# A change to a kernel

A Trainium2 kernel in Tile for eight cores. Each change is traced through the code before it is run; then its result is given, and at the end why.

## The reference

~~~python
import numpy as np
import jax
import jax.numpy as jnp
def _softmax(x, axis=-1):
    return jax.nn.softmax(x, axis=axis)
def _gelu(x):
    return jax.nn.gelu(x, approximate=True)
def _silu(x):
    return jax.nn.silu(x)
def _sigmoid(x):
    return jax.nn.sigmoid(x)
def _layernorm(x, axis=-1, eps=1e-05):
    m = jnp.mean(x, axis=axis, keepdims=True)
    v = jnp.var(x, axis=axis, keepdims=True)
    return (x - m) / jnp.sqrt(v + eps)
def _scatter_add(tgt, idx, src, axis=0):
    return tgt.at[idx].add(src)
def _segment_sum(src, seg, n):
    return jax.ops.segment_sum(src, seg, n)
kernel_name = 'mk_macaron_d1_jaxref_r4_bfa9d4'
def setup_float32(seed: int=0):
    np.random.seed(seed)
    _w = jnp.asarray
    def _L0_attn_setup():
        import math
        import jax, jax.numpy as jnp
        import numpy as np
        A = 256
        H = 16
        HS = A // H
        M = 64
        ITERS = 6
        def split_heads(t):
            B, L, _ = t.shape
            return t.reshape(B, L, H, HS).transpose(0, 2, 1, 3)
        def moore_penrose_pinv(x, num_iter):
            abs_x = jnp.abs(x)
            col = abs_x.sum(axis=-1).max(axis=-1)
            row = abs_x.sum(axis=-2).max(axis=-1)
            z = jnp.swapaxes(x, -1, -2) / (col * row)[..., None, None]
            I = jnp.eye(x.shape[-1], dtype=x.dtype)
            for _ in range(num_iter):
                xz = x @ z
                z = 0.25 * z @ (13.0 * I - xz @ (15.0 * I - xz @ (7.0 * I - xz)))
            return z
        key = jax.random.key(0)
        ks = jax.random.split(key, 6)
        x = jax.random.normal(ks[0], (4, 1024, A), dtype=jnp.float32)
        s = 1.0 / math.sqrt(A)
        Wk = jax.random.normal(ks[1], (A, A), dtype=jnp.float32) * s
        Wq = jax.random.normal(ks[2], (A, A), dtype=jnp.float32) * s
        Wv = jax.random.normal(ks[3], (A, A), dtype=jnp.float32) * s
        Wo = jax.random.normal(ks[4], (A, A), dtype=jnp.float32) * s
        bo = jnp.zeros((A,), dtype=jnp.float32)
        return {'x': x, 'Wk': Wk, 'Wq': Wq, 'Wv': Wv, 'Wo': Wo, 'bo': bo}
    _L0_attn_in = _L0_attn_setup()
    def _L0_ffn_setup():
        import jax, jax.numpy as jnp
        import numpy as np
        B, S, H, F, E = (1, 512, 256, 512, 8)
        def _swiglu(x, wg, wu, wd):
            return jax.nn.silu(x @ wg.T) * (x @ wu.T) @ wd.T
        key = jax.random.key(0)
        ks = jax.random.split(key, 8)
        sc = 1.0 / np.sqrt(H)
        scf = 1.0 / np.sqrt(F)
        return {'hidden_states': jax.random.normal(ks[0], (B, S, H), jnp.float32), 'gate_w': jax.random.normal(ks[1], (E, H), jnp.float32) * sc, 'shared_gate': jax.random.normal(ks[2], (F, H), jnp.float32) * sc, 'shared_up': jax.random.normal(ks[3], (F, H), jnp.float32) * sc, 'shared_down': jax.random.normal(ks[4], (H, F), jnp.float32) * scf, 'r_gate': jax.random.normal(ks[5], (E, F, H), jnp.float32) * sc, 'r_up': jax.random.normal(ks[6], (E, F, H), jnp.float32) * sc, 'r_down': jax.random.normal(ks[7], (E, H, F), jnp.float32) * scf}
    _L0_ffn_in = _L0_ffn_setup()
    _d = {'L0_attn_x': _L0_attn_in['x'], 'L0_attn_Wk': _L0_attn_in['Wk'], 'L0_attn_Wq': _L0_attn_in['Wq'], 'L0_attn_Wv': _L0_attn_in['Wv'], 'L0_attn_Wo': _L0_attn_in['Wo'], 'L0_attn_bo': _L0_attn_in['bo'], 'L0_ffn_gate_w': _L0_ffn_in['gate_w'], 'L0_ffn_shared_gate': _L0_ffn_in['shared_gate'], 'L0_ffn_shared_up': _L0_ffn_in['shared_up'], 'L0_ffn_shared_down': _L0_ffn_in['shared_down'], 'L0_ffn_r_gate': _L0_ffn_in['r_gate'], 'L0_ffn_r_up': _L0_ffn_in['r_up'], 'L0_ffn_r_down': _L0_ffn_in['r_down']}
    _x0 = _d['L0_attn_x']
    _d['L0_attn_x'] = jax.random.normal(jax.random.fold_in(jax.random.key(0), 1), (8, 512, 256), dtype=_x0.dtype)
    del _x0
    return _d
def reference_float32(L0_attn_x, L0_attn_Wk, L0_attn_Wq, L0_attn_Wv, L0_attn_Wo, L0_attn_bo, L0_ffn_gate_w, L0_ffn_shared_gate, L0_ffn_shared_up, L0_ffn_shared_down, L0_ffn_r_gate, L0_ffn_r_up, L0_ffn_r_down):
    def _L0_attn_ref(x, Wk, Wq, Wv, Wo, bo):
        import math
        import jax, jax.numpy as jnp
        import numpy as np
        A = 256
        H = 16
        HS = A // H
        M = 64
        ITERS = 6
        def split_heads(t):
            B, L, _ = t.shape
            return t.reshape(B, L, H, HS).transpose(0, 2, 1, 3)
        def moore_penrose_pinv(x, num_iter):
            abs_x = jnp.abs(x)
            col = abs_x.sum(axis=-1).max(axis=-1)
            row = abs_x.sum(axis=-2).max(axis=-1)
            z = jnp.swapaxes(x, -1, -2) / (col * row)[..., None, None]
            I = jnp.eye(x.shape[-1], dtype=x.dtype)
            for _ in range(num_iter):
                xz = x @ z
                z = 0.25 * z @ (13.0 * I - xz @ (15.0 * I - xz @ (7.0 * I - xz)))
            return z
        B, L, _ = x.shape
        k = split_heads(x @ Wk)
        q = split_heads(x @ Wq)
        v = split_heads(x @ Wv)
        q = q / math.sqrt(HS)
        denom = L // M
        q_l = q.reshape(B, H, M, denom, HS).sum(axis=-2) / denom
        k_l = k.reshape(B, H, M, denom, HS).sum(axis=-2) / denom
        s1 = jax.nn.softmax(jnp.einsum('bhld,bhmd->bhlm', q, k_l), axis=-1)
        s2 = jax.nn.softmax(jnp.einsum('bhmd,bhnd->bhmn', q_l, k_l), axis=-1)
        s3 = jax.nn.softmax(jnp.einsum('bhmd,bhld->bhml', q_l, k), axis=-1)
        z_star = moore_penrose_pinv(s2, ITERS)
        out = s1 @ (z_star @ (s3 @ v))
        out = out.transpose(0, 2, 1, 3).reshape(B, L, A)
        return out @ Wo + bo
    def _L0_ffn_ref(hidden_states, gate_w, shared_gate, shared_up, shared_down, r_gate, r_up, r_down):
        import jax, jax.numpy as jnp
        import numpy as np
        B, S, H, F, E = (1, 512, 256, 512, 8)
        def _swiglu(x, wg, wu, wd):
            return jax.nn.silu(x @ wg.T) * (x @ wu.T) @ wd.T
        b, s, h = hidden_states.shape
        x = hidden_states.reshape(-1, h)
        shared_out = _swiglu(x, shared_gate, shared_up, shared_down)
        logits = x @ gate_w.T
        top_id = jnp.argmax(logits, axis=-1)
        score = jax.nn.sigmoid(jnp.max(logits, axis=-1))
        xs = x * score[:, None]
        def body(acc, ws):
            wg, wu, wd, e = ws
            xe = jnp.where((top_id == e)[:, None], xs, 0.0)
            return (acc + _swiglu(xe, wg, wu, wd), None)
        acc0 = jnp.zeros_like(x)
        routed_out, _ = jax.lax.scan(body, acc0, (r_gate, r_up, r_down, jnp.arange(E)))
        return (shared_out + routed_out).reshape(b, s, h)
    x = L0_attn_x
    x = x + 0.5 * _L0_ffn_ref(_layernorm(x, axis=-1), L0_ffn_gate_w, L0_ffn_shared_gate, L0_ffn_shared_up, L0_ffn_shared_down, L0_ffn_r_gate, L0_ffn_r_up, L0_ffn_r_down)
    x = x + _L0_attn_ref(_layernorm(x, axis=-1), L0_attn_Wk, L0_attn_Wq, L0_attn_Wv, L0_attn_Wo, L0_attn_bo)
    x = x + 0.5 * _L0_ffn_ref(_layernorm(x, axis=-1), L0_ffn_gate_w, L0_ffn_shared_gate, L0_ffn_shared_up, L0_ffn_shared_down, L0_ffn_r_gate, L0_ffn_r_up, L0_ffn_r_down)
    return x
_drawn_inputs = setup_float32
def setup_float32(seed=0):
    import zlib
    import numpy as np
    out = dict(_drawn_inputs(seed))
    spreads = {'L0_attn_bo': (0.0, 0.1)}
    factors = {}
    for name, (base, spread) in spreads.items():
        noise = np.random.default_rng([zlib.crc32(name.encode()), seed]).standard_normal(out[name].shape)
        drawn = base * np.exp(spread * noise) if base else spread * noise
        out[name] = jnp.asarray(drawn.astype(out[name].dtype))
    for name, factor in factors.items():
        out[name] = (out[name] * factor).astype(out[name].dtype)
    return out
def setup_inputs():
    return {k: jnp.asarray(v).astype(jnp.bfloat16) for k, v in setup_float32(0).items()}
def reference(**inputs):
    out = reference_float32(**{k: v.astype(jnp.float32) for k, v in inputs.items()})
    return jax.tree.map(lambda v: v.astype(jnp.bfloat16), out)
~~~

## The kernel

This version passes the check below. Parts that the changes do not touch are left out, as marked.

~~~python
import concourse.bass as bass
import concourse.tile as tile
from concourse import mybir
from concourse.replica_groups import CoreAddress, get_dma_mask_from_physical, logical_to_physical_core_id
BF = mybir.dt.bfloat16
F16 = mybir.dt.float16
F32 = mybir.dt.float32
ALU = mybir.AluOpType
ACTF = mybir.ActivationFunctionType
AX = mybir.AxisListType
ALL = ("core_a", "core_b", "hbm")
def input_shard_spec():
# ... lines 13 to 18 left out
def A(t):
    return t[tuple(slice(None) for _ in t.shape)]
def bc(ap, dim, n):
    shape = list(ap.shape)
    shape[dim] = n
    return ap.broadcast_to(shape)
class K:
    def __init__(self, tc, ins, outs):
# ... lines 27 to 33 stand in the diff
        nc = self.nc
        sb = self.sb
        import numpy as np
        import ml_dtypes
        p = np.arange(128)
        cols = {}
# ... lines 40 to 47 stand in the diff
        ind[row == 0, :64] = -1.0
        ind[row == 1, 64:] = -1.0
        cols["ind"] = ind
        cols["pool16"] = (p[:, None] // 8 == np.arange(16)[None]) * 0.125
        half = (p[:, None] // 64 == np.arange(2)[None]).astype(float)
        cols["bones"] = np.repeat(half, 64, axis=1)
        cols["b32"] = np.repeat(half, 16, axis=1)
        def table(cols, npdt, dt, nm, eng):
            data = np.concatenate(list(cols.values()), axis=1).astype(npdt)
            t = sb([data.shape[0], data.shape[1]], dt, nm)
            eng.dma_start(out=t[:], in_=A(nc.inline_tensor(data, name="tab_" + nm)))
            o = 0
            for k, v in cols.items():
                setattr(self, k, t[:, o:o + v.shape[1]])
                o += v.shape[1]
        table({"idb": cols.pop("idb")}, ml_dtypes.bfloat16, BF, "cid", nc.sync)
        def later():
            fc = {}
            fc["sid"] = p[:, None] + 128.0 * np.arange(8)[None]
            fc["rev8"] = np.tile(8.0 - np.arange(8)[None], (128, 4))
            fc["mask2"] = (p[:, None] % 32 // 16 == np.arange(2)[None]).astype(float)
            fc["hm"] = half
# ... lines 70 to 77 stand in the diff
            table(hc, np.float16, F16, "cf16", nc.sync)
        self.eps = sb([128, 1], F32, "eps")
        nc.vector.memset(self.eps[:], 1e-5)
        self.ones = sb([128, 128], BF, "ones")
        nc.vector.memset(self.ones[:], 1.0)
        self.nones = sb([128, 128], BF, "nones")
# ... lines 84 to 87 left out
    def copy(self, eng, out, in_):
        if eng == "a":
            self.nc.scalar.copy(out, in_)
        else:
            self.nc.vector.tensor_copy(out, in_)
    def wpiece(self, pieces, out, nat, tag="ps"):
        nc = self.nc
        for i0 in range(0, len(pieces), 4):
            part = pieces[i0:i0 + 4]
            n = len(part) * 128
            pt = self.ps([128, n], BF, tag)
            for i, (m, a, j) in enumerate(part):
                nc.tensor.transpose(pt[:, i * 128:(i + 1) * 128], nat[m][:, a, j * 128:(j + 1) * 128], self.idb[:])
            self.copy("da"[i0 // 4 % 2], out[:, i0 * 128:i0 * 128 + n], pt[:])
    def layernorm(self, x, nm, engs):
# ... lines 103 to 112 left out
        nc.scalar.activation(ln[:], mv[:, :, 1], ACTF.Ln, bias=self.eps[:])
        nc.scalar.activation(rs[:], ln[:], ACTF.Exp, scale=-0.5)
        if "a" in engs:
            nc.vector.scalar_tensor_tensor(nmr[:], mv[:, :, 0], -1.0, rs[:], ALU.mult, ALU.mult)
        hi = self.sb([128, 4, 256], BF, nm + "hi")
        for c in range(4):
            if engs[c] == "a":
                nc.scalar.activation(hi[:, c, :], x[c], ACTF.Identity, scale=rs[:, c:c + 1], bias=nmr[:, c:c + 1])
            else:
                nc.vector.tensor_scalar(hi[:, c, :], x[c], mv[:, c, 0:1], rs[:, c:c + 1], ALU.subtract, ALU.mult)
        return hi, rs
    def split(self, src, nm, shape, tags=(None, None)):
        hi, lo = self.sb(shape, BF, nm + "_h", tag=tags[0]), self.sb(shape, BF, nm + "_l", tag=tags[1])
        self.nc.vector.tensor_copy(A(hi), src)
        self.nc.vector.tensor_tensor(A(lo), src, A(hi), ALU.subtract)
        return hi, lo
    def gate_weights(self, gw):
        nc, sb = self.nc, self.sb
        sm = sb([8, 1], F32, "gsm")
        nc.vector.reduce_sum(sm[:], gw[:], AX.X)
        nc.vector.tensor_scalar(sm[:], sm[:], 1.0 / 256, None, ALU.mult)
        gc = sb([8, 256], F32, "gc")
        nc.vector.tensor_scalar(gc[:], gw[:], sm[:], None, ALU.subtract)
# ... lines 136 to 138 left out
        for k in range(2):
            for h in range(2):
                nc.tensor.transpose(gp[:, k, h, :], parts[k][:, h * 128:(h + 1) * 128], self.idb[0:8, 0:8])
        nc.vector.tensor_copy(self.gwT[:], gp[:])
    def logits1(self, xT):
        lg = self.ps([128, 4, 8], tag="pv")
        for c in range(4):
            for k in range(4):
                self.nc.tensor.matmul(lg[:, c, :], xT[:, k % 2, c * 128:(c + 1) * 128], self.gwT[:, k // 2, k % 2, :], start=(k == 0), stop=(k == 3))
        return lg
    def wo_gate(self):
        nc, sb = self.nc, self.sb
        tp = self.ps([128, 2, 256], BF)
        for h in range(2):
            for d in range(2):
                nc.tensor.transpose(tp[:, h, d * 128:(d + 1) * 128], self.wo[:, d, h * 128:(h + 1) * 128], self.idb[:])
        woT = sb([128, 2, 256], BF, "woT")
        nc.scalar.copy(woT[:], tp[:])
        bp = self.ps([128, 2, 2], BF)
        for h in range(2):
            nc.tensor.transpose(bp[:, h, 0:1], self.bo[0:1, h * 128:(h + 1) * 128], self.idb[0:1, 0:1])
        boT = sb([128, 2], BF, "boT")
        nc.vector.tensor_copy(boT[:], bp[:, :, 0])
        gp = self.ps([128, 2, 8])
        for d in range(2):
            for k in range(4):
                nc.tensor.matmul(gp[:, d, :], woT[:, k % 2, d * 128:(d + 1) * 128], self.gwT[:, k // 2, k % 2, :], start=(k == 0), stop=(k == 3))
        self.wog = self.split(gp[:], "wog", [128, 2, 8])
        gb = self.ps([1, 8])
        for k in range(4):
            nc.tensor.matmul(gb[:], boT[:, k % 2:k % 2 + 1], self.gwT[:, k // 2, k % 2, :], start=(k == 0), stop=(k == 3))
        self.bog = self.split(gb[:], "bog", [1, 8])
# ... lines 171 to 182 left out
        lg = self.ps([128, 4, 8], tag="pv")
# ... lines 184 to 192 left out
    def xtrans(self, xn, out, engs):
        nc = self.nc
        for h in range(2):
            pt = self.ps([128, 512], BF)
# ... lines 197 to 207 left out
    def ffn(self, x, xs, nm, two_phase, logits, engs):
        nc, tc = self.nc, self.tc
        sb, ps = self.sb, self.ps
        PE = mybir.EngineType.PE
        with tc.manual_schedule(engines={PE}):
# ... lines 213 to 218 left out
            with tc.high_priority():
                mx = sb([128, 4], F32, "mx")
                nc.vector.reduce_max(mx[:], lg[:], AX.X)
                eq = sb([128, 4, 8], F32, "eq")
                nc.vector.tensor_tensor(eq[:], lg[:], bc(mx[:].unsqueeze(2), 2, 8), ALU.is_ge)
                nc.vector.tensor_mul(eq[:], eq[:], self.rev8[:])
                mc = sb([128, 4], F32, "mc")
                nc.vector.reduce_max(mc[:], eq[:], AX.X)
                oh = sb([128, 4, 8], BF, "oh")
                nc.vector.tensor_tensor(oh[:], eq[:], bc(mc[:].unsqueeze(2), 2, 8), ALU.is_equal)
                sc = sb([128, 4], F32, "sc")
                nc.vector.tensor_tensor(sc[:], mx[:], rs[:], ALU.mult)
                ex = nc.scalar.activation(sc[:], sc[:], ACTF.Exp, scale=-1.0)
# ... lines 232 to 238 left out
            with tc.high_priority():
# ... lines 240 to 247 left out
                nc.vector.reduce_sum(rank[:], t[:], AX.X)
                slot = sb([128, 4], F32, "slot")
                nc.vector.tensor_scalar(slot[:], mc[:], -128.0, 1024.0, ALU.mult, ALU.add)
# ... lines 251 to 253 left out
                nc.vector.scalar_tensor_tensor(slot[:], ov[:], 4096.0, slot[:], ALU.mult, ALU.add)
            hT = sb([128, 2, 512], BF, "fhT")
            with tc.high_priority():
                self.xtrans(hi, hT, "ad" if two_phase else "aa")
            P = sb([128, 4, 1024], BF, "P", tag="big1")
            for c in range(4):
                nc.vector.tensor_scalar(P[:, c, :], self.iotas[:], slot[:, c:c + 1], sc[:, c:c + 1], ALU.is_equal, ALU.mult)
            dg = sb([128, 4, 128], F16, "dg")
            for c in range(4):
                nc.vector.tensor_scalar(dg[:, c, :], self.idh[:], slot[:, c:c + 1], None, ALU.mult)
            ovs = sb([128, 1], F32, "ovs")
            nc.vector.reduce_sum(ovs[:], ov[:], AX.X)
# ... lines 266 to 275 left out
            def shared_act(f, gu):
                sg = self.sbuf2.tile([128, 512], BF, name=f"ssg{f}{nm}", tag="ssg")
                with tc.issue_after(pre.ins):
                    nc.scalar.activation(sg[:], gu[0][:], ACTF.Silu)
                nc.vector.scalar_tensor_tensor(sh[:, f, :], gu[1][:], 0.5, sg[:], ALU.mult, ALU.mult)
# ... lines 281 to 290 left out
            nc.scalar.copy(srow[:], srow_p[:])
# ... lines 292 to 295 left out
            PT = sb([128, 8, 512], BF, "PT", tag="big2")
            xsT = sb([128, 2, 1024], BF, "xsT")
            for hf in range(2):
                for h in range(2):
# ... lines 300 to 302 left out
                    self.copy("da"[h], xsT[:, h, hf * 512:(hf + 1) * 512], pp[:])
            ye = sb([128, 8, 256], BF, "ye")
            he = sb([128, 8, 512], BF, "he")
            sg = sb([128, 8, 512], BF, "sg")
            def W(e):
                return (self.wall[0][:, e, :], self.wall[1][:, e, :])
            def gu(p_, base, fn, e, fs):
                for i, f in enumerate(fs):
                    for h in range(2):
                        nc.tensor.matmul(p_[:, i * 128:(i + 1) * 128], fn(W(e), h, f), xsT[:, h, e * 128:(e + 1) * 128], start=(h == 0), stop=(h == 1))
            def silu(e, g_):
                with tc.issue_after(pre.ins):
# ... lines 315 to 326 stand in the diff
                    silu(e, g_)
                    u_ = ps([128, 384])
                    gu(u_, 0, self.wu, e, range(3))
                    nc.vector.tensor_mul(he[:, e, :384], u_[:], sg[:, e, :384])
                for e in range(9):
                    if e < 8:
# ... lines 333 to 343 left out
                        u_ = ps([128, 512])
                        gu(u_, 0, self.wu, e, range(4))
                        nc.vector.tensor_mul(he[:, e, :], u_[:], sg[:, e, :])
                    if e:
                        down(e - 1)
            if two_phase:
# ... lines 350 to 356 stand in the diff
                    nc.tensor.matmul(y_, sh[:, f, c * 128:(c + 1) * 128], self.wd(self.shw, f), start=(f == 0), stop=False)
                for e in range(8):
                    nc.tensor.matmul(y_, PT[:, e, c * 128:(c + 1) * 128], ye[:, e, :], start=False, stop=(e == 7 and not two_phase))
                if two_phase:
                    nc.tensor.matmul(y_, self.idb[:], x[:, c, :], start=False, stop=True)
                else:
                    nc.vector.tensor_add(self.xo[:, c, :], y_, x[:, c, :])
        return fin
    def overflow(self, ovi, ov, oh, sc, hi, x, pre, nm, restore):
        nc, tc = self.nc, self.tc
        sb, ps = self.sb, self.ps
        cnt = nc.values_load(ovi[0:1, 0:1], min_val=0, max_val=512)
        with tc.If(cnt > 0), tc.manual_schedule(engines={mybir.EngineType.Activation}):
            nc.scalar.preload_act_table_set("silu_and_others")
            xs = sb([128, 4, 256], BF, "ovxs")
            for c in range(4):
                nc.vector.tensor_scalar(xs[:, c, :], hi[:, c, :], sc[:, c:c + 1], None, ALU.mult)
            xT = sb([128, 2, 512], BF, "ovxT")
            self.xtrans(xs, xT, "da")
            m = sb([128, 4, 8], F32, "ovm")
            nc.vector.tensor_tensor(m[:], oh[:], bc(ov[:].unsqueeze(2), 2, 8), ALU.mult)
            nc.vector.tensor_scalar(m[:], m[:], 0.5, None, ALU.mult)
            with tc.For_i(0, 8) as e:
                W = [w[:, bass.ds(e, 1), :].rearrange("p a f -> p (a f)") for w in self.wall]
# ... lines 381 to 383 left out
                for f in range(4):
                    g_, u_ = ps([128, 512]), ps([128, 512])
                    for h in range(2):
                        nc.tensor.matmul(g_[:], self.wg(W, h, f), xT[:, h, :], start=(h == 0), stop=(h == 1))
                    for h in range(2):
                        nc.tensor.matmul(u_[:], self.wu(W, h, f), xT[:, h, :], start=(h == 0), stop=(h == 1))
                    s_ = sb([128, 512], BF, "ovs_")
# ... lines 391 to 397 stand in the diff
            if restore:
                nc.scalar.preload_act_table_set("natural_log_exp_and_others")
    def attn(self, x1p):
        nc, tc = self.nc, self.tc
        sb, ps = self.sb, self.ps
# ... lines 403 to 416 stand in the diff
                        nc.tensor.matmul(dst[:, d, :], w[:, h, d * 128:(d + 1) * 128], xlT[:, h, :], start=(h == 0), stop=(h == 1))
            QL = sb([128, 2, 2, 64], BF, "QL")
            KL = sb([128, 2, 2, 64], BF, "KL")
            for par in range(2):
# ... lines 421 to 428 stand in the diff
                    nc.tensor.matmul(l2[g][:, d, :], QL[r, d], klT[r, d, :], start=True, stop=True)
            m2 = [sb([128, 4], F32, f"m2{G}") for G in range(2)]
            e2 = [sb([128, 4, 64], F32, f"e2{G}") for G in range(2)]
            r2 = [sb([128, 4], F32, f"r2{G}") for G in range(2)]
            for G in range(2):
                for gl in range(2):
                    nc.vector.reduce_max(m2[G][:, 2 * gl:2 * gl + 2], l2[2 * G + gl][:], AX.X, negate=True)
            for i in range(4):
                nc.scalar.activation(e2[0][:, i, :], l2[i // 2][:, i % 2, :], ACTF.Exp, bias=m2[0][:, i:i + 1], accum_out=r2[0][:, i:i + 1])
            for gl in range(2):
                i = slice(2 * gl, 2 * gl + 2)
                nc.vector.tensor_tensor(e2[1][:, i, :], l2[2 + gl][:], bc(m2[1][:, i].unsqueeze(2), 2, 64), ALU.add)
            nc.scalar.activation(e2[1][:], e2[1][:], ACTF.Exp)
            for G in range(2):
# ... lines 443 to 518 stand in the diff
            xnT = sb([128, 2, 512], BF, "fhT")
            for h in range(2):
                pt = ps([128, 512], BF)
                for c in range(4):
                    nc.tensor.transpose(pt[:, c * 128:(c + 1) * 128], xn[:, c, h * 128:(h + 1) * 128], self.idb[:])
                self.copy("ad"[h], xnT[:, h, :], pt[:])
                yield
# ... lines 526 to 532 stand in the diff
                    nc.tensor.matmul(p_[:], w[:, h, d * 128:(d + 1) * 128], xnT[:, h, :], start=(h == 0), stop=(h == 1))
                nc.scalar.mul(dst[:, d, :], p_[:], scale)
            v = sb([128, 4, 8, 33], BF, "v")
            nc.gpsimd.memset(v[:, :, :, 32:33], 1.0)
            def s3max(d):
                bank = [ps([128, 512]) for g in range(4)]
                for g in range(4):
                    r = slice(32 * g, 32 * g + 32)
                    nc.tensor.matmul(bank[g][:], QL[r, d], kT[r, d, :], start=True, stop=True)
                for g in range(4):
                    nc.vector.reduce_max(self.m3[:, d, g, 0:1], bank[g][:], AX.X)
            def s1max(d):
                bank = [ps([128, 4, 2, 64]) for g in range(4)]
                for c in range(4):
                    for g in range(4):
                        r = slice(32 * g, 32 * g + 32)
# ... lines 549 to 587 stand in the diff
                        r = slice(32 * g, 32 * g + 32)
                        nc.tensor.matmul(bank[g][:, c, :], self.nones[r, :], m3T[r, d, :], start=True, stop=False)
                    for g in range(4):
                        r = slice(32 * g, 32 * g + 32)
# ... lines 592 to 598 stand in the diff
                    nc.tensor.matmul(wp[:, p, :], E3[:, c, p, :], v[:, c, p, :], start=(c == 0), stop=(c == 3))
                if p == 3:
                    yield
            rw = sb([128, 8, 1], F32, "rw")
            nc.vector.reciprocal(rw[:], wp[:, :, 32:33])
            Wst = sb([128, 8, 16], BF, "Wst")
            for par in range(2):
                r = slice(par * 64, par * 64 + 64)
# ... lines 607 to 647 stand in the diff
        fill = filler()
        for it in range(6):
            run = [steps(G, it) for G in range(2)]
            for s_ in range(3):
                for G in range(2):
                    with tc.high_priority():
                        next(run[G])
# ... lines 655 to 661 stand in the diff
        with tc.high_priority():
            Mb = self.Mb
            mp = ps([128, 8, 16], tag="pv")
            for G in range(2):
                for i in range(4):
# ... lines 667 to 673 stand in the diff
            num = [ps([128, 512], tag="pv") for d in range(2)]
            for d in range(2):
                for g in range(4):
                    nc.tensor.matmul(num[d][g * 32:(g + 1) * 32, :], Mb[:, d * 4 + g], T["E1"][:, d * 4 + g, :], start=True, stop=True)
            for hf in range(2):
                t = slice(hf * 256, hf * 256 + 256)
                for d in range(2):
                    nc.vector.tensor_mul(oT[:, d, t], num[d][:, t], T["rden"][:, d, t])
            for c in range(4):
                for d in range(2):
                    nc.tensor.matmul(xp[c][:], oT[:, d, c * 128:(c + 1) * 128], self.wo[:, d, :], start=False, stop=(d == 1))
        return xp, oT
    def run(self):
        tc, nc, ins = self.tc, self.nc, self.ins
        self.n = 0
        groups = [list(range(8))]
        with tc.sbuf_pool(name="sbuf", bufs=1) as self.sbuf, tc.sbuf_pool(name="sbuf2", bufs=2) as self.sbuf2, \
                tc.psum_pool(name="psum", bufs=4) as self.psum:
# ... lines 692 to 696 left out
            def load(d, pre, k, a, eng, key):
                i = ("gate", "up", "down").index(k) + (3 if d is shn else 0)
                d[k] = every[:, i].rearrange("p c f -> p (c f)").rearrange("p (a f) -> p a f", a=a)
                eng.dma_start(out=d[k], in_=A(ins[key]).flatten().rearrange("(a p f) -> p a f", a=a, p=128))
# ... lines 701 to 704 left out
            nc.sync.dma_start(out=x[:], in_=A(ins["L0_attn_x"]).flatten().rearrange("(c p f) -> p c f", c=4, p=128))
# ... lines 706 to 711 left out
            for k in ("q", "k", "v", "o"):
                t = sb([128, 2, 256], BF, "w" + k)
                setattr(self, "w" + k, t)
                nc.sync.dma_start(out=t[:], in_=A(ins["L0_attn_W" + k]).flatten().rearrange("(a p f) -> p a f", a=2, p=128))
            self.bo = sb([128, 256], BF, "bo")
            nc.gpsimd.memset(self.bo[:], 0.0)
            nc.sync.dma_start(out=self.bo[0:1, :], in_=A(ins["L0_attn_bo"]).unsqueeze(0))
# ... lines 719 to 724 stand in the diff
            wown = [sb([128, n], BF, f"wown{i}") for i, n in enumerate((1792, 1280))]
            self.wall = [sb([128, 8, n], BF, f"wall{i}") for i, n in enumerate((1792, 1280))]
            self.shw = [sb([128, n], BF, f"shw{i}") for i, n in enumerate((1792, 1280))]
            pa = [("gate", a, j) for j in range(2) for a in range(4)] + [("up", a, j) for j in range(2) for a in range(3)]
            pb = [("up", 3, j) for j in range(2)] + [("down", a, j) for j in range(4) for a in range(2)]
            PE = mybir.EngineType.PE
            with tc.manual_schedule(engines={PE}):
                self.wpiece(pa, wown[0], own)
                self.wpiece(pb, wown[1], own)
                with tc.collective(replica_groups=groups, shared_outs=[self.wall[0][:], self.wall[1][:]], sems=2) as cc:
                    for i in range(2):
                        cc.remote_dma_broadcast_einops(self.wall[i][:], wown[i][:], remote_sem=cc.sems[i], repeat="R p f -> S p R f")
                    for i in range(2):
                        cc.wait_inc(cc.sems[i], 16, acquire=[self.wall[i][:]])
                xT = sb([128, 2, 512], BF, "xT")
                self.xtrans(x, xT, "da")
# ... lines 741 to 745 left out
            x1p = self.ffn(x, [x[:, c, :] for c in range(4)], "f1", True, lambda: self.logits1(xT), "dddd")
            x2p, oT = self.attn(x1p)
            x2 = sb([128, 4, 256], F32, "x2")
            self.ffn(x2, [t[:] for t in x2p], "f2", False, lambda: self.logits2(oT), "dada")
            self.send(every, self.xo, groups)
    def send(self, every, xo, groups):
        tc, nc = self.tc, self.nc
        out = self.outs[0]
        with tc.collective(replica_groups=groups, shared_outs=[every[:]], sems=4) as cc:
            for arm in tc.SwitchCoreId([mybir.EngineType.Pool]):
                r = arm.logical % 8
                base = arm.logical - r
                if r == 0:
# ... lines 759 to 761 left out
                    for c in range(4):
                        cc.wait_inc(cc.sems[c], n, acquire=[every[:, :, c, :]])
                    cc.wait_entry_barrier(synchronizes=[every[:]])
                else:
                    pid, rid, mask = self.route(arm, r, 0)
                    for c in range(4):
                        cc.remote_dma(every[:, r, c, :], xo[:, c, :], remote_sem=cc.sems[c], pid=pid, routing_id=rid, dma_engine_mask=mask)
# ... lines 769 to 779 left out
~~~

## The check

Each version is built for the chip and then run in the instruction-level simulator with its race detector on. The run must end, and the outputs must be finite and agree with the reference within bounds. A version can fail by a data race, a semaphore race, a deadlock, NaN or inf, wrong values, a read of memory that it has not written, or a refusal by the build. The simulator fills memory that was never written with NaN and refuses most reads of bytes that still belong to an earlier tile. Tile gives a tile its slot at its first write; tiles of one tag take their slots in the order in which the code first writes them, while other ready work may be reordered; a deadlock over slots is found when the kernel is built.

## Change 1, to the kernel above

~~~diff
--- before.py
+++ after.py
@@ -27,7 +27,7 @@
         self.tc, self.nc, self.ins, self.outs = tc, tc.nc, ins, outs
     def ps(self, shape, dt=F32, tag="ps"):
         self.n += 1
-        return self.psum.tile(shape, dt, name=f"{tag}{self.n}", tag=tag, bufs={"ps": 6, "pv": 2}[tag])
+        return self.psum.tile(shape, dt, name=f"{tag}{self.n}", tag=tag, bufs={"ps": 4, "pv": 2, "pw": 2}[tag])
     def sb(self, shape, dt, name, tag=None):
         return self.sbuf.tile(shape, dt, name=name, tag=tag or name)
     def consts(self):
@@ -40,8 +40,7 @@
         cols["idb"] = np.eye(128)
         cols["U"] = (p[:, None] < p[None, :]).astype(float)
         cols["ist"] = (p[:, None] % 64 == np.arange(64)[None]).astype(float)
-        for k, f in (("i13", 13.0),):
-            cols[k] = np.tile(cols["ist"] * f, (1, 4))
+        cols["i13"] = -13.0 * cols["ist"]
         cols["i7"] = -7.0 * cols.pop("ist")
         row = np.arange(128) % 32
         ind = np.zeros((128, 128))
@@ -70,8 +69,6 @@
             table(fc, np.float32, F32, "cf32", nc.sync)
             self.rev8 = self.rev8.rearrange("p (a b) -> p a b", a=4)
             table(cols, ml_dtypes.bfloat16, BF, "cbf", nc.sync)
-            for k in ("i13",):
-                setattr(self, k, getattr(self, k).rearrange("p (a b) -> p a b", a=4))
             self.bones = self.bones.rearrange("p (a b) -> p a b", a=2)
             self.b32 = self.b32.rearrange("p (a b) -> p a b", a=2)
             hc = {"idh": np.eye(128), "iotas": np.tile(np.arange(1024.0)[None], (128, 1))}
@@ -315,12 +312,13 @@
                     nc.scalar.activation(sg[:, e, :], g_[:], ACTF.Silu)
             last = [None]
             def down(e):
-                y_ = ps([128, 256])
+                y_ = ps([128, 256], tag="pw")
                 for f in range(4):
                     nc.tensor.matmul(y_[:], he[:, e, f * 128:(f + 1) * 128], self.wd(W(e), f), start=(f == 0), stop=(f == 3))
                 last[0] = nc.scalar.copy(ye[:, e, :], y_[:])
                 nc.vector.tensor_scalar(PT[:, e, :], srow[:], self.sid[:, e:e + 1], 0.5, ALU.is_equal, ALU.mult)
             if two_phase:
+                self.wo_gate()
                 for e in range(8):
                     g_ = ps([128, 512])
                     gu(g_, 0, self.wg, e, range(4))
@@ -350,7 +348,7 @@
                 with tc.issue_after(last[0].ins):
                     nc.scalar.preload_act_table_set("natural_log_exp_and_others")
             self.overflow(ovi, ov, oh, sc, hi, x, pre, nm, two_phase)
-            fin = [ps([128, 256], tag="pv" if c < 2 else "ps")[:] for c in range(4)]
+            fin = [ps([128, 256])[:] for c in range(4)]
             for c in range(4):
                 y_ = fin[c]
                 for f in range(4):
@@ -391,7 +389,7 @@
                     nc.scalar.activation(s_[:], g_[:], ACTF.Silu)
                     nc.vector.tensor_mul(h_[:, f, :], u_[:], s_[:])
                 for c in range(4):
-                    y_ = ps([128, 256])
+                    y_ = ps([128, 256], tag="pw")
                     for f in range(4):
                         nc.tensor.matmul(y_[:], h_[:, f, c * 128:(c + 1) * 128], self.wd(W, f), start=(f == 0), stop=(f == 3))
                     nc.vector.scalar_tensor_tensor(x[:, c, :], y_[:], me[:, c, :], x[:, c, :], ALU.mult, ALU.add)
@@ -403,14 +401,14 @@
         with tc.high_priority():
             xn, _ = self.layernorm(x1p, "a", "dada")
         with tc.high_priority():
-            xlp = ps([128, 2, 64])
+            xlp = ps([128, 2, 64], tag="pv")
             for h in range(2):
                 for c in range(4):
                     nc.tensor.matmul(xlp[:, h, c * 16:(c + 1) * 16], xn[:, c, h * 128:(h + 1) * 128], self.pool16[:], start=True, stop=True)
             xlT = sb([128, 2, 64], BF, "xlT")
             nc.vector.tensor_copy(xlT[:], xlp[:])
-            qlp = ps([128, 2, 64])
-            klp = ps([128, 2, 64])
+            qlp = ps([128, 2, 64], tag="pw")
+            klp = ps([128, 2, 64], tag="pw")
             for dst, w in ((qlp, self.wq), (klp, self.wk)):
                 for d in range(2):
                     for h in range(2):
@@ -421,8 +419,8 @@
                 nc.vector.tensor_scalar(QL[:, :, par, :], qlp[:], self.mask2[:, par:par + 1], 0.25, ALU.mult, ALU.mult)
             klT = sb([128, 2, 64], BF, "klT")
             nc.scalar.copy(klT[:], klp[:])
-            X, XT, cc = [], [], []
-            l2 = [ps([128, 2, 64]) for g in range(4)]
+            X, XT, XX, cc = [], [], [], []
+            l2 = [ps([128, 2, 64], tag="pv" if g % 2 else "pw") for g in range(4)]
             for d in range(2):
                 for g in range(4):
                     r = slice(32 * g, 32 * g + 32)
@@ -443,76 +441,79 @@
                 if G:
                     nc.vector.reduce_sum(r2[1][:], e2[1][:], AX.X)
                 nc.vector.reciprocal(r2[G][:], r2[G][:])
-                Xd = sb([128, 4, 64], BF, f"X{G}")
-                nc.vector.tensor_tensor(Xd[:], e2[G][:], bc(r2[G][:].unsqueeze(2), 2, 64), ALU.mult)
-                X.append(Xd)
+                XX.append(self.zy[G][1])
+                X.append(XX[G][:, 4:8])
+                nc.vector.tensor_tensor(X[G], e2[G][:], bc(r2[G][:].unsqueeze(2), 2, 64), ALU.mult)
             for G in range(2):
-                xt = ps([128, 4, 64], BF)
+                xt = ps([128, 4, 64], BF, tag="pw")
                 for i in range(4):
                     for par in range(2):
                         r = slice(par * 64, par * 64 + 64)
                         nc.tensor.transpose(xt[r, i, :], X[G][r, i, :], self.idb[r, r])
-                XTd = sb([128, 4, 64], BF, f"XT{G}")
-                nc.scalar.copy(XTd[:], xt[:])
-                XT.append(XTd)
+                XT.append(XX[G][:, 0:4])
+                nc.scalar.copy(XT[G], xt[:])
             for G in range(2):
-                cs = ps([128, 4, 64])
-                nc.tensor.matmul(cs[:], self.bones[:], X[G][:], start=True, stop=True)
+                cs = ps([128, 4, 64], tag="pv")
+                nc.tensor.matmul(cs[:], self.bones[:], X[G], start=True, stop=True)
                 cm = sb([128, 4], F32, f"cm{G}")
                 nc.vector.reduce_max(cm[:], cs[:], AX.X)
                 nc.vector.reciprocal(cm[:], cm[:])
                 cc.append(bc(cm[:].unsqueeze(2), 2, 64))
         x1h = sb([128, 4, 256], BF, "x1h", tag="sh")
         x1l = sb([128, 4, 256], BF, "x1l", tag="xsT")
-        for c in range(4):
-            nc.scalar.copy(x1h[:, c, :], x1p[c])
-            nc.vector.tensor_tensor(x1l[:, c, :], x1p[c], x1h[:, c, :], ALU.subtract)
+        x1f = sb([128, 4, 256], F32, "x1f", tag="x2")
+        for c in range(4):
+            nc.scalar.copy(x1f[:, c, :], x1p[c])
+            nc.gpsimd.tensor_copy(x1h[:, c, :], x1f[:, c, :])
+            nc.gpsimd.tensor_tensor(x1l[:, c, :], x1f[:, c, :], x1h[:, c, :], ALU.subtract)
         def mm(out, l, rr, start=True, stop=True):
             for i in range(4):
                 for par in range(2):
                     r = slice(par * 64, par * 64 + 64)
-                    nc.tensor.matmul(out[r, i, :], l[r, i, :], rr[r, i, :], start=start, stop=stop)
-        y, z = list(X), list(XT)
-        def mm2(out, l0, r0, l1, r1):
-            for i in range(4):
-                for j, (l, rr) in enumerate(((l0, r0), (l1, r1))):
-                    for par in range(2):
-                        r = slice(par * 64, par * 64 + 64)
-                        lh = l[r, i, :] if len(l.shape) == 3 else l[r, :]
-                        nc.tensor.matmul(out[r, i, :], lh, rr[r, i, :], start=(j == 0), stop=(j == 1))
+                    nc.tensor.matmul(out[r, i, :], l[r, i, :], rr[r, i, :], start=start, stop=stop and (start or i == 3))
+        def diag(out, k, rr):
+            for par in range(2):
+                r = slice(par * 64, par * 64 + 64)
+                nc.tensor.matmul(out[r], k[r], rr[r], start=True, stop=False)
+        zy = list(XX)
         def steps(G, it):
             def tl(nm, n=1):
                 return self.sbuf2.tile([128, n * 4, 64], BF, name=f"{nm}{G}_{it}", tag=f"{nm}{G}")
-            STT, TT = nc.vector.scalar_tensor_tensor, nc.vector.tensor_tensor
-            Am, H, AV, zy = tl("A"), tl("H"), tl("AV", 2), tl("zy", 2)
+            last = it == 5
+            Am, H, AV, new = tl("A"), tl("H"), tl("AV", 2), self.zy[G][it % 2]
+            z, y = zy[G][:, 0:4], zy[G][:, 4:8]
             a = ps([128, 4, 64], tag="pv")
-            mm(a, XT[G], z[G])
+            mm(a, XT[G], z)
             if it == 0:
-                TT(Am[:], a[:], cc[G], ALU.mult)
+                nc.vector.tensor_tensor(Am[:], a[:], cc[G], ALU.mult)
             else:
                 nc.scalar.copy(Am[:], a[:])
-            STT(H[:], Am[:], 15.0, self.i13[:], ALU.mult, ALU.subtract)
-            yield
-            b = ps([128, 8, 64], tag="pv")
-            mm(b[:, 0:4], Am, Am)
-            mm2(b[:, 4:8], self.i7, y[G], Am, y[G])
+            nc.vector.tensor_scalar(H[:], Am[:], 15.0, None, ALU.mult)
+            yield
+            b = ps([128, 8, 64], tag="pw")
+            diag(b, self.i7, zy[G][:, 4:12])
+            mm(b[:, 4:8], Am, Am, start=False, stop=False)
+            mm(b[:, 0:4], Am, y, start=False)
             nc.scalar.copy(AV[:], b[:])
-            A2, V = AV[:, 0:4], AV[:, 4:8]
-            yield
-            b = ps([128, 8, 64], tag="pv")
-            if it < 5:
-                mm2(b[:, 0:4], V, A2, y[G], H)
-            mm2(b[:, 4:8], A2, V, H, y[G])
+            V, A2 = AV[:, 0:4], AV[:, 4:8]
+            yield
+            c = ps([128, 8, 64], tag="pv")
+            j = 4 if last else 0
+            diag(c[:, j:], self.i13, zy[G][:, j:8])
+            if not last:
+                mm(c[:, 0:4], y, H, start=False, stop=False)
+            mm(c[:, 4:8], H, y, start=False, stop=False)
+            if not last:
+                mm(c[:, 0:4], V, A2, start=False, stop=False)
+            mm(c[:, 4:8], A2, V, start=False)
             if it == 0:
                 for j in range(2):
-                    STT(zy[:, 4 * j:4 * j + 4], b[:, 4 * j:4 * j + 4], -0.25, cc[G], ALU.mult, ALU.mult)
+                    nc.vector.scalar_tensor_tensor(new[:, 4 * j:4 * j + 4], c[:, 4 * j:4 * j + 4], -0.25, cc[G], ALU.mult, ALU.mult)
+            elif G:
+                nc.vector.tensor_scalar(new[:, j:8], c[:, j:], -0.25, None, ALU.mult)
             else:
-                j = 4 if it == 5 else 0
-                if G:
-                    nc.vector.tensor_scalar(zy[:, j:], b[:, j:], -0.25, None, ALU.mult)
-                else:
-                    nc.scalar.mul(zy[:, j:], b[:, j:], -0.25)
-            z[G], y[G] = zy[:, 0:4], zy[:, 4:8]
+                nc.scalar.mul(new[:, j:8], c[:, j:], -0.25)
+            zy[G] = new
             yield
         T = {}
         def filler():
@@ -526,7 +527,7 @@
             kT = sb([128, 2, 512], BF, "kT")
             qT = sb([128, 2, 512], BF, "qT")
             for par in range(2):
-                nc.vector.tensor_scalar(KL[:, :, par, :], klT[:], self.mask2[:, par:par + 1], None, ALU.mult)
+                nc.gpsimd.tensor_scalar(KL[:, :, par, :], klT[:], self.mask2[:, par:par + 1], None, ALU.mult)
             def proj(dst, w, d, scale):
                 p_ = ps([128, 512])
                 for h in range(2):
@@ -549,39 +550,16 @@
                         nc.tensor.matmul(bank[g][:, c], qT[r, d, c * 128:(c + 1) * 128], KL[r, d], start=True, stop=True)
                 for g in range(4):
                     nc.vector.reduce_max(self.m1[:, :, d, g, 0:2], bank[g][:], AX.X)
-            proj(kT, self.wk, 0, 1.0)
-            yield
-            s3max(0)
-            yield
-            proj(kT, self.wk, 1, 1.0)
-            yield
-            s3max(1)
-            yield
-            proj(qT, self.wq, 0, 0.25)
-            yield
-            s1max(0)
-            yield
-            proj(qT, self.wq, 1, 0.25)
-            yield
-            s1max(1)
-            yield
-            for c in range(4):
-                p_ = ps([128, 8, 32])
-                for h in range(2):
-                    nc.tensor.matmul(p_[:], xnT[:, h, c * 128:(c + 1) * 128], self.wv[:, h, :], start=(h == 0), stop=(h == 1))
-                nc.scalar.copy(v[:, c, :, 0:32], p_[:])
-                if c % 2:
-                    yield
-            self.wo_gate()
-            yield
-            m3p = ps([128, 2, 128], BF)
-            for d in range(2):
-                nc.tensor.transpose(m3p[:, d, :], self.m3[:, d].rearrange("p a b -> p (a b)"), self.idb[:])
+            E3 = sb([128, 4, 8, 128], BF, "E3", tag="big1")
+            E1 = sb([128, 8, 512], BF, "E1", tag="big2")
             m3T = sb([128, 2, 128], BF, "m3T")
-            nc.vector.tensor_copy(m3T[:], m3p[:])
-            yield
-            E3 = sb([128, 4, 8, 128], BF, "E3", tag="big1")
-            for d in range(2):
+            m1T = sb([128, 2, 512], BF, "m1T")
+            rden = sb([128, 2, 512], F32, "rden", tag="ye")
+            T["E1"], T["rden"] = E1, rden
+            def e3(d):
+                m3p = ps([128, 128], BF)
+                nc.tensor.transpose(m3p[:], self.m3[:, d].rearrange("p a b -> p (a b)"), self.idb[:])
+                nc.vector.tensor_copy(m3T[:, d], m3p[:])
                 bank = [ps([128, 4, 128]) for g in range(4)]
                 for c in range(4):
                     for g in range(4):
@@ -592,7 +570,65 @@
                         nc.tensor.matmul(bank[g][:, c, :], kT[r, d, c * 128:(c + 1) * 128], QL[r, d], start=False, stop=True)
                 for g in range(4):
                     nc.scalar.activation(E3[:, :, d * 4 + g, :], bank[g][:], ACTF.Exp)
+            def e1(d):
+                m1p = ps([128, 512], BF)
+                for c in range(4):
+                    nc.tensor.transpose(m1p[:, c * 128:(c + 1) * 128], self.m1[:, c, d].rearrange("p a b -> p (a b)"), self.idb[:])
+                self.copy("d", m1T[:, d, :], m1p[:])
+                bank = [ps([128, 512]) for g in range(4)]
+                for g in range(4):
+                    r = slice(32 * g, 32 * g + 32)
+                    nc.tensor.matmul(bank[g][:], KL[r, d], qT[r, d, :], start=True, stop=False)
+                for g in range(4):
+                    r = slice(32 * g, 32 * g + 32)
+                    nc.tensor.matmul(bank[g][:], self.ind[r, :], m1T[r, d, :], start=False, stop=True)
+                for g in range(4):
+                    nc.scalar.activation(E1[:, d * 4 + g, :], bank[g][:], ACTF.Exp)
+            def vproj(c):
+                p_ = ps([128, 8, 32])
+                for h in range(2):
+                    nc.tensor.matmul(p_[:], xnT[:, h, c * 128:(c + 1) * 128], self.wv[:, h, :], start=(h == 0), stop=(h == 1))
+                nc.scalar.copy(v[:, c, :, 0:32], p_[:])
+            def den(d):
+                dn = ps([128, 512])
+                for g in range(4):
+                    nc.tensor.matmul(dn[g * 32:(g + 1) * 32, :], self.b32[:], E1[:, d * 4 + g, :], start=True, stop=True)
+                nc.scalar.activation(rden[:, d, :], dn[:], ACTF.Ln)
+                nc.scalar.activation(rden[:, d, :], rden[:, d, :], ACTF.Exp, scale=-1.0)
+            self.x1T = [sb([128, 2, 512], BF, "x1hT", tag="xT"), sb([128, 2, 512], BF, "x1lT", tag="x")]
+            def x1t(i, h):
+                pt = ps([128, 512], BF)
+                for c in range(4):
+                    nc.tensor.transpose(pt[:, c * 128:(c + 1) * 128], (x1h, x1l)[i][:, c, h * 128:(h + 1) * 128], self.idb[:])
+                self.copy("d", self.x1T[i][:, h, :], pt[:])
+            for d in range(2):
+                proj(kT, self.wk, d, 1.0)
                 yield
+                s3max(d)
+                yield
+            for d in range(2):
+                proj(qT, self.wq, d, 0.25)
+                yield
+            e3(0)
+            yield
+            s1max(0)
+            yield
+            e3(1)
+            yield
+            s1max(1)
+            yield
+            for c in range(4):
+                vproj(c)
+                if c % 2:
+                    yield
+            e1(0)
+            yield
+            den(0)
+            yield
+            e1(1)
+            yield
+            den(1)
+            yield
             wp = ps([128, 8, 33])
             for p in range(8):
                 for c in range(4):
@@ -607,41 +643,9 @@
                 nc.vector.tensor_tensor(Wst[r], wp[r, :, par * 16:par * 16 + 16], bc(rw[r], 2, 16), ALU.mult)
             T["W"] = Wst
             yield
-            m1T = sb([128, 2, 512], BF, "m1T")
-            for d in range(2):
-                m1p = ps([128, 512], BF)
-                for c in range(4):
-                    nc.tensor.transpose(m1p[:, c * 128:(c + 1) * 128], self.m1[:, c, d].rearrange("p a b -> p (a b)"), self.idb[:])
-                self.copy("da"[d], m1T[:, d, :], m1p[:])
-                yield
-            E1 = sb([128, 8, 512], BF, "E1", tag="big2")
-            rden = sb([128, 2, 512], F32, "rden", tag="ye")
-            T["E1"], T["rden"] = E1, rden
-            for d in range(2):
-                bank = [ps([128, 512]) for g in range(4)]
-                for g in range(4):
-                    r = slice(32 * g, 32 * g + 32)
-                    nc.tensor.matmul(bank[g][:], KL[r, d], qT[r, d, :], start=True, stop=False)
-                for g in range(4):
-                    r = slice(32 * g, 32 * g + 32)
-                    nc.tensor.matmul(bank[g][:], self.ind[r, :], m1T[r, d, :], start=False, stop=True)
-                for g in range(4):
-                    nc.scalar.activation(E1[:, d * 4 + g, :], bank[g][:], ACTF.Exp)
-                yield
-            for d in range(2):
-                dn = ps([128, 512])
-                for g in range(4):
-                    nc.tensor.matmul(dn[g * 32:(g + 1) * 32, :], self.b32[:], E1[:, d * 4 + g, :], start=True, stop=True)
-                nc.scalar.activation(rden[:, d, :], dn[:], ACTF.Ln)
-                nc.scalar.activation(rden[:, d, :], rden[:, d, :], ACTF.Exp, scale=-1.0)
-                yield
-            self.x1T = [sb([128, 2, 512], BF, "x1hT", tag="xT"), sb([128, 2, 512], BF, "x1lT", tag="x")]
-            for i, t in enumerate((x1h, x1l)):
+            for i in range(2):
                 for h in range(2):
-                    pt = ps([128, 512], BF)
-                    for c in range(4):
-                        nc.tensor.transpose(pt[:, c * 128:(c + 1) * 128], t[:, c, h * 128:(h + 1) * 128], self.idb[:])
-                    self.copy("ad"[h], self.x1T[i][:, h, :], pt[:])
+                    x1t(i, h)
                     yield
             self.logits_x1()
             yield
@@ -655,7 +659,7 @@
                 next(fill, None)
         for _ in fill:
             pass
-        xp = [ps([128, 256]) for c in range(4)]
+        xp = [ps([128, 256], tag="pw" if c < 2 else "ps") for c in range(4)]
         for c in range(4):
             for i, (l, r_) in enumerate(((self.idb, x1h[:, c, :]), (self.idb, x1l[:, c, :]), (self.ones, self.bo[:]))):
                 nc.tensor.matmul(xp[c][:], l[:], r_, start=(i == 0), stop=False)
@@ -667,7 +671,7 @@
                     p = 4 * (i % 2) + 2 * G + i // 2
                     for par in range(2):
                         r = slice(par * 64, par * 64 + 64)
-                        nc.tensor.matmul(mp[r, p, :], y[G][r, i, :], T["W"][r, p, :], start=True, stop=True)
+                        nc.tensor.matmul(mp[r, p, :], zy[G][r, 4 + i, :], T["W"][r, p, :], start=True, stop=True)
             for par in range(2):
                 nc.vector.tensor_copy(Mb[64 * par:64 * par + 64, :, par, :], mp[64 * par:64 * par + 64])
             oT = sb([128, 2, 512], BF, "oT")
@@ -719,6 +723,10 @@
             self.m3 = sb([128, 2, 4, 32], BF, "m3")
             self.m1 = sb([128, 4, 2, 4, 32], BF, "m1")
             self.Mb = sb([128, 8, 2, 16], BF, "Mb")
+            self.zy = [[sb([128, 12, 64], BF, f'zy{G}{i}') for i in range(2)] for G in range(2)]
+            for G in range(2):
+                for i in range(2):
+                    nc.gpsimd.memset(self.zy[G][i][:, 8:12], 0.0)
             for t in (self.m3, self.m1, self.Mb):
                 nc.gpsimd.memset(A(t), 0.0)
             nc.scalar.preload_act_table_set("natural_log_exp_and_others")
~~~

### Trace

1. The diff in order.
- `ps`: tag "ps" goes from 6 to 4 bufs, and new tag "pw" gets 2; "pv" stays at 2.
- `consts`: `i13` becomes one [128,64] block of -13·I, and its rearrange goes.
- `down` and the overflow `y_` take "pw"; `wo_gate` moves into ffn f1; `fin` is four "ps" tiles.
- `attn` head: `xlp` takes "pv", `qlp`/`klp` "pw", `l2` alternates pw, pv. X and XT become views of `self.zy[G][1]`; `xt` takes "pw", `cs` "pv".
- `x1f` (tag "x2") is added, with x1h/x1l made on GpSimd from it.
- `mm`, `diag` and `steps` are rewritten, with `zy` in two persistent tiles per G.
- The filler is split into functions and reordered; KL moves to GpSimd.
- `xp` takes pw, pw, ps, ps; `mp` reads `zy[G][r, 4 + i, :]`.
- `run`: four `zy` tiles [128,12,64] BF, with columns 8:12 memset to 0.

2. PSUM count: 4 + 2 + 2 = 8 tiles, each padded to a bank, and the Trainium skill's PSUM page gives 8 banks per partition. Largest tile: [128,8,64] fp32 = 2048 B, exactly one bank. It fits.

3. Can slots block? `fin` holds all four "ps" slots after f1. `xlp`, `qlp`, `klp`, `l2`, `xt` and `cs` use pv and pw only. l2[0] and l2[2] follow qlp and klp in pw, freed by the QL writes and the klT copy. l2[1] follows xlp's tag in pv. `xt` waits for l2[0], read by reduce_max and the exp. x1p is freed by the layernorm and the `x1f` copies, neither needing a "ps" tile. `e3` needs m3p and then four banks: the fourth waits for the m3T copy, which does not depend on the banks. `e1` is the same with m1p. `xp` puts two in pw after the last `b` is copied out, and two in ps. `num` and `mp` stay in pv. In f2, pw and two ps slots are freed by reads of x2p, while `xtrans` has two more. No cycle appears.

4. Engines and operands. `x1f` is filled by ScalarE from PSUM, so the GpSimd copy and subtract read SBUF only. KL reads klT and mask2, both SBUF. `x1f` is [128,4,256] F32, the same shape as `x2`, which is written later. These are legal.

5. Is `wo_gate` early enough and fed? It reads self.wo, self.bo and gwT, all loaded or made before f1's expert loop; logits1 already used gwT. Its tiles are transient "ps". `wog` and `bog` are then consumed in the filler and f2. Closed.

6. The diagonal start. `diag(b, self.i7, zy[G][:, 4:12])` has lhsT [64,64] and rhs [64,8,64], 512 columns: columns 0:4 get -7y, columns 4:8 get -7 times the zero pad. par 0 writes partitions 0:64 and par 1 writes 64:128, so each start clears its own two quadrants. Later matmuls with start False find bits set on all 512 columns and add. Then b[4:8] = A·A and b[0:4] = Ay - 7y, matching `V, A2 = AV[:, 0:4], AV[:, 4:8]`. The pad was written by the memset in `run`, and `new[:, j:8]` never touches 8:12. Closed.

7. The second group. c = -13·[z,y], plus zH and Hy with H = 15A, plus V·A2 products, then times -0.25. That equals 0.25(13z - 15zA + 7zA² - zA³), the former algebra. At it = 5, j = 4: only 4:8 is started, added to and stored, and `mp` reads 4 + i. Closed. it = 0 leaves `j` at 1 after its inner loop, unused afterwards.

8. Who owns the bytes of XT? `XX.append(self.zy[G][1])`, `XT.append(XX[G][:, 0:4])`, `X.append(XX[G][:, 4:8])`. Every step runs `mm(a, XT[G], z)`, where XT must stay X transposed for all six trips. The destination is `new = self.zy[G][it % 2]`.
- it 0: reads zy[1] (XT and X), writes zy[0]. Right.
- it 1: a = X·z1, with XT in zy[1][0:4] and z1 in zy[0]. Right. Then `new` is zy[1], and the nc.scalar.mul (G = 0) or tensor_scalar (G = 1) writes new[:, 0:8], including columns 0:4.
- it 2: `mm(a, XT[G], z)` has lhsT = zy[1][:, 0:4], which now holds z2, and z = zy[1][:, 0:4] as well. a = z2ᵀ·z2, not X·z2.
- it 3: lhsT is still z2 and the moving operand is z3; then zy[1] becomes z4.
- it 5: lhsT is z4 and z is z5.

9. Does anything restore or separate XT? No line rebinds `XT[G]` and no copy of it exists; formerly `XT{G}` was a tile of its own. Tile orders it 1's write after it 1's read and before it 2's read, so no race is raised: the read is ordered and of written bytes. It simply gets other numbers.

10. Size of the effect. s2 is a softmax of small logits (averages over 8 tokens), so X has one singular value near 1 and others of roughly 0.03 to 0.06. The true inverse needs 1/σ, about 20 to 30, built by a growth near 3.25 per trip. After two correct trips z is about 0.3 to 0.5 there; with a = zᵀz the fixed point is z = 1, so it stalls near 1 to 1.6. The query-dependent part of the attention is mostly lost, and the second FFN's argmax can change expert for tokens near a tie.

11. Could it overflow instead? With z near 1 or 2, a stays near 1 to 3 and the cubic gives factors near 1; the top direction sits at 1. Larger σ, about 0.3, would blow up in these powers, but such values are not expected from these inputs. Finite is likelier.

12. Forecast. The overwrite of XT at it 1, read from it 2 on, is certain on every schedule; slots, PSUM starts and operands all closed. Wrong values are expected, with a small chance of overflow and a smaller one that the bound absorbs the error.

Verdict before the run: it gives wrong values (chance of passing: 5 in 100).

### Result

The version gave wrong values.

~~~text
AssertionError: relative error 1.911529e-01 > 2e-2
assert 0.1911529409100848 < 0.02
~~~

## Trying a fix

Step 8 found it: `new[:, 0:8]` at it 1 overwrites `XT[G]`, a view of `self.zy[G][1]`, giving relative error 1.911529e-01 against 2e-2. XT needs a tile outside the ping-pong, while columns 0:4 still need the first z. X is not read after it 0.

~~~diff
--- before.py
+++ after.py
@@ -451,6 +451,8 @@
                         r = slice(par * 64, par * 64 + 64)
                         nc.tensor.transpose(xt[r, i, :], X[G][r, i, :], self.idb[r, r])
-                XT.append(XX[G][:, 0:4])
-                nc.scalar.copy(XT[G], xt[:])
+                XTd = sb([128, 4, 64], BF, f"XT{G}")
+                nc.scalar.copy(XTd[:], xt[:])
+                nc.vector.tensor_copy(XX[G][:, 0:4], XTd[:])
+                XT.append(XTd)
             for G in range(2):
                 cs = ps([128, 4, 64], tag="pv")
~~~

Each `mm(a, XT[G], z)` now reads X transposed from a tile nothing rewrites, and it 0 still finds z beside y. The cost is 512 B per partition for each G, 1024 B in all, which likely fits; no PSUM slot is added. What remains is rounding: `H` is now 15A in bf16 before the 13 is taken off, an error the bound should absorb. Chance of passing: 87 in 100.

The patched version passed the check.

The pass confirms that XT in a tile of its own gives values within the bound, and that its bytes fit; neither the size of the rounding nor the copies' order was tested alone, and the patched version was not run on a chip. The patch cures the fault. It gives up XT living only in the view, for 1024 B per partition and one VectorE copy per G. The first z could instead be copied straight from `xt`.

## Why change 1 failed

The rule comes from the code: a view of a reused buffer is live until its last read, and here that is the `mm(a, XT[G], z)` of the sixth trip. Tile orders the accesses but cannot tell that the old value was still wanted, so no race or NaN arises and a chip would compute the same wrong product. The earlier kernel was protected by its separate `XT{G}` tiles.

The trace in hindsight. Step 8 decided it, by running the trips against `it % 2`. Recounted against the printed lines, the algebra of step 7 holds. The patched version's pass agrees with the closures of steps 2 to 7 as far as the simulator checks them. Step 10's singular values and the stall near 1 to 1.6, and step 11's expectation of finite values, were estimates; the result settles that the output was finite and the error above the bound, but not the intermediate sizes. Step 5's claim that `wog` and `bog` are consumed in the filler and f2 rested on left-out lines.

To carry over. When a change turns a loop-invariant tile into a view of a ping-pong buffer, run the buffer index for each trip and check that none writes the view's columns before the last read of it.
